# A change to a kernel

A Trainium2 kernel in Tile for eight cores. Each change is traced through the code before it is run; then its result is given, and at the end why.

## The reference

~~~python
import numpy as np
import jax
import jax.numpy as jnp
def _softmax(x, axis=-1):
    return jax.nn.softmax(x, axis=axis)
def _gelu(x):
    return jax.nn.gelu(x, approximate=True)
def _silu(x):
    return jax.nn.silu(x)
def _sigmoid(x):
    return jax.nn.sigmoid(x)
def _layernorm(x, axis=-1, eps=1e-05):
    m = jnp.mean(x, axis=axis, keepdims=True)
    v = jnp.var(x, axis=axis, keepdims=True)
    return (x - m) / jnp.sqrt(v + eps)
def _scatter_add(tgt, idx, src, axis=0):
    return tgt.at[idx].add(src)
def _segment_sum(src, seg, n):
    return jax.ops.segment_sum(src, seg, n)
kernel_name = 'mk_adj_preln_d2_adj_r2_b9e55c'
def setup_float32(seed: int=0):
    np.random.seed(seed)
    _w = jnp.asarray
    def _rec_inputs():
        import jax
        import jax.numpy as jnp
        _gk = jax.random.key(0)
        x = 0.0001732 + 1 * jax.random.normal(jax.random.fold_in(_gk, 1), (5120, 64), jnp.float32)
        _w = (1.0 + jnp.arange(5120, dtype=jnp.float32)) ** (-0.5)
        _w = _w / _w.mean()
        _pij = jnp.clip(0.00078125 * _w[:, None] * _w[None, :], 0.0, 1.0)
        _a = jax.random.uniform(jax.random.fold_in(_gk, 2), (5120, 5120)) < _pij
        _af = _a.astype(jnp.float32)
        _af = _af * jax.random.uniform(jax.random.fold_in(_gk, 3), (5120, 5120), jnp.float32, 0.05, 0.02)
        adj = _af
        return (x, adj)
    x, adj = _rec_inputs()
    def _L0_gnn_setup():
        import jax, jax.numpy as jnp
        import numpy as np
        N_USERS = 2048
        N_ITEMS = 3072
        EMB = 64
        LN_EPS = 1e-05
        key = jax.random.key(0)
        ks = jax.random.split(key, 10)
        N = N_USERS + N_ITEMS
        ego = jax.random.normal(ks[0], (N, EMB), jnp.float32)
        adj = (jax.random.uniform(ks[1], (N, N), jnp.float32) < 0.01).astype(jnp.float32) * 0.02
        xav = float(np.sqrt(6.0 / (EMB + EMB)))
        W_u = jax.random.uniform(ks[2], (EMB, EMB), jnp.float32, -xav, xav)
        W_i = jax.random.uniform(ks[3], (EMB, EMB), jnp.float32, -xav, xav)
        diag_u = jax.random.uniform(ks[4], (N_USERS,), jnp.float32, 0.99, 1.01)
        diag_i = jax.random.uniform(ks[5], (N_ITEMS,), jnp.float32, 0.99, 1.01)
        par_u = jax.random.uniform(ks[6], (2,), jnp.float32, 0.0, 0.99)
        par_i = jax.random.uniform(ks[7], (2,), jnp.float32, 0.0, 0.99)
        ln_gamma = jnp.ones((EMB,), jnp.float32)
        ln_beta = jnp.zeros((EMB,), jnp.float32)
        return {'ego_embeddings': ego, 'adj': adj, 'W_u': W_u, 'diag_u': diag_u, 'par_u': par_u, 'W_i': W_i, 'diag_i': diag_i, 'par_i': par_i, 'ln_gamma': ln_gamma, 'ln_beta': ln_beta}
    _L0_gnn_all = _L0_gnn_setup()
    _L0_gnn_in = {k: v for k, v in _L0_gnn_all.items() if k in ('W_u', 'diag_u', 'par_u', 'W_i', 'diag_i', 'par_i', 'ln_gamma', 'ln_beta')}
    del _L0_gnn_all
    def _L1_gnn_setup():
        import jax, jax.numpy as jnp
        import numpy as np
        N = 8192
        F_IN = 64
        F_OUT = 64
        key = jax.random.key(0)
        k1, k2, k3 = jax.random.split(key, 3)
        features = jax.random.normal(k1, (N, F_IN), dtype=jnp.float32)
        adj = jax.random.uniform(k2, (N, N), dtype=jnp.float32)
        W = jax.random.normal(k3, (F_OUT, 2 * F_IN), dtype=jnp.float32)
        return {'features': features, 'adj': adj, 'W': W}
    _L1_gnn_all = _L1_gnn_setup()
    _L1_gnn_in = {k: v for k, v in _L1_gnn_all.items() if k in ('W',)}
    del _L1_gnn_all
    return {'x': x, 'adj': adj, 'L0_gnn_W_u': _L0_gnn_in['W_u'], 'L0_gnn_diag_u': _L0_gnn_in['diag_u'], 'L0_gnn_par_u': _L0_gnn_in['par_u'], 'L0_gnn_W_i': _L0_gnn_in['W_i'], 'L0_gnn_diag_i': _L0_gnn_in['diag_i'], 'L0_gnn_par_i': _L0_gnn_in['par_i'], 'L0_gnn_ln_gamma': _L0_gnn_in['ln_gamma'], 'L0_gnn_ln_beta': _L0_gnn_in['ln_beta'], 'L1_gnn_W': _L1_gnn_in['W']}
def reference_float32(x, adj, L0_gnn_W_u, L0_gnn_diag_u, L0_gnn_par_u, L0_gnn_W_i, L0_gnn_diag_i, L0_gnn_par_i, L0_gnn_ln_gamma, L0_gnn_ln_beta, L1_gnn_W):
    import jax
    import jax.numpy as jnp
    def _L0_gnn_ref(ego_embeddings, adj, W_u, diag_u, par_u, W_i, diag_i, par_i, ln_gamma, ln_beta):
        import jax, jax.numpy as jnp
        import numpy as np
        N_USERS = 2048
        N_ITEMS = 3072
        EMB = 64
        LN_EPS = 1e-05
        nu = diag_u.shape[0]
        res = ego_embeddings
        ego_u = ego_embeddings[:nu]
        ego_i = ego_embeddings[nu:]
        u = par_u[0] * par_u[1] * (diag_u[:, None] * ego_u @ W_u) + ego_u
        i = par_i[0] * par_i[1] * (diag_i[:, None] * ego_i @ W_i) + ego_i
        e = jnp.concatenate([u, i], axis=0)
        h = adj @ (adj.T @ e)
        mu = jnp.mean(h, axis=-1, keepdims=True)
        var = jnp.var(h, axis=-1, keepdims=True)
        out = (h - mu) * jax.lax.rsqrt(var + LN_EPS) * ln_gamma + ln_beta + res
        return out
    def _L1_gnn_ref(features, adj, W):
        import jax, jax.numpy as jnp
        import numpy as np
        N = 8192
        F_IN = 64
        F_OUT = 64
        neigh = jnp.matmul(adj, features)
        deg = jnp.sum(adj, axis=1, keepdims=True) + 1.0
        neigh = neigh / deg
        data = jnp.concatenate([features, neigh], axis=-1)
        return jnp.matmul(data, W.T)
    h = jnp.maximum(_layernorm(x, axis=-1), 0.0)
    x = x + _L0_gnn_ref(h, adj, L0_gnn_W_u, L0_gnn_diag_u, L0_gnn_par_u, L0_gnn_W_i, L0_gnn_diag_i, L0_gnn_par_i, L0_gnn_ln_gamma, L0_gnn_ln_beta)
    h = jnp.maximum(_layernorm(x, axis=-1), 0.0)
    x = x + _L1_gnn_ref(h, adj, L1_gnn_W)
    return x
_drawn_inputs = setup_float32
def setup_float32(seed=0):
    import zlib
    import numpy as np
    out = dict(_drawn_inputs(seed))
    spreads = {'L0_gnn_ln_gamma': (1.0, 0.2), 'L0_gnn_ln_beta': (0.0, 0.1)}
    factors = {'L0_gnn_diag_u': 8.0, 'L0_gnn_W_i': 3.483, 'L0_gnn_diag_i': 8.0}
    for name, (base, spread) in spreads.items():
        noise = np.random.default_rng([zlib.crc32(name.encode()), seed]).standard_normal(out[name].shape)
        drawn = base * np.exp(spread * noise) if base else spread * noise
        out[name] = jnp.asarray(drawn.astype(out[name].dtype))
    for name, factor in factors.items():
        out[name] = (out[name] * factor).astype(out[name].dtype)
    return out
def setup_inputs():
    return {k: jnp.asarray(v).astype(jnp.bfloat16) for k, v in setup_float32(0).items()}
def reference(**inputs):
    out = reference_float32(**{k: v.astype(jnp.float32) for k, v in inputs.items()})
    return jax.tree.map(lambda v: v.astype(jnp.bfloat16), out)
~~~

## The kernel

This version passes the check below. Lines that stand in the diff are not repeated here, as marked.

~~~python
import concourse.bass as bass
from concourse import mybir
from concourse.masks import make_identity
BF = mybir.dt.bfloat16
F32 = mybir.dt.float32
ALU = mybir.AluOpType
ACTF = mybir.ActivationFunctionType
AX = mybir.AxisListType
GROUPS = [list(range(8))]
# ... lines 10 to 22 stand in the diff
        tc.psum_pool(name="ps", bufs=1) as ps,
# ... lines 24 to 256 stand in the diff
~~~

## The check

Each version is built for the chip and then run in the instruction-level simulator with its race detector on. The run must end, and the outputs must be finite and agree with the reference within bounds. A version can fail by a data race, a semaphore race, a deadlock, NaN or inf, wrong values, a read of memory that it has not written, or a refusal by the build. The simulator fills memory that was never written with NaN and refuses most reads of bytes that still belong to an earlier tile. Tile gives a tile its slot at its first write; tiles of one tag take their slots in the order in which the code first writes them, while other ready work may be reordered; a deadlock over slots is found when the kernel is built.

## Change 1, to the kernel above

~~~diff
--- before.py
+++ after.py
@@ -10,13 +10,56 @@
 P = 128
 NT = 40
 EPS = 1e-5
+LAT = {("PE", "PE"): 0.0, ("DVE", "DVE"): 0.13, ("ACT", "ACT"): 0.05}
+class Plan:
+    def __init__(self):
+        self.ops = []
+    def op(self, engs, deps, fn, prio=0.0, ready=0.0, banks=None, frees=None):
+        o = dict(engs=engs, deps=[d for d in deps if d is not None], fn=fn, prio=prio, ready=ready,
+                 banks=banks, frees=frees, i=len(self.ops))
+        self.ops.append(o)
+        return o
+    def run(self, banks):
+        free = {"PE": 0.0, "DVE": 0.0, "ACT": 0.0}
+        pool = {b: 0.0 for b in banks}
+        left = list(self.ops)
+        while left:
+            best = None
+            for o in left:
+                if any("end" not in d for d in o["deps"]):
+                    continue
+                if o["banks"] and not pool:
+                    continue
+                for eng, dur in o["engs"]:
+                    t = max([o["ready"]] + [d["end"] + LAT.get((d["eng"], eng), 0.18 if eng != "NET" else 0.0)
+                                            for d in o["deps"]])
+                    if o["banks"]:
+                        t = max(t, min(pool.values()))
+                    t = max(t, free.get(eng, 0.0))
+                    flex = dur if len(o["engs"]) > 1 else 0.0
+                    key = (t + flex * 0.5, o["prio"], o["i"])
+                    if best is None or key < best[0]:
+                        best = (key, o, eng, t, dur)
+            _, o, eng, t, dur = best
+            o["eng"], o["start"], o["end"] = eng, t, t + dur
+            if eng in free:
+                free[eng] = t + dur
+            if o["banks"]:
+                b = min(pool, key=pool.get)
+                del pool[b]
+                o["bank"] = b
+            if o["frees"]:
+                pool[o["frees"]["bank"]] = t + dur + 0.18
+            left.remove(o)
+        for o in sorted(self.ops, key=lambda o: o["start"]):
+            o["fn"](o)
 def input_shard_spec():
     mesh = ("core_a", "core_b", "hbm")
     return {"adj": (None, mesh), "x": (mesh, None)}
 def kernel(tc, ins, outs):
     nc = tc.nc
     adj, x, out = ins["adj"], ins["x"], outs[0]
-    PE = mybir.EngineType.PE
+    ET = mybir.EngineType
     with (
         tc.sbuf_pool(name="sb", bufs=1) as sb,
         tc.sbuf_pool(name="wk", bufs=3) as wk,
@@ -24,233 +67,322 @@
     ):
         def bank(i, shape, dt, name):
             return ps.tile(shape, dt, offset=i * 2048, name=name)
+        pl = Plan()
+        V, S, T_ = nc.vector, nc.scalar, nc.tensor
+        dep = mybir.DependencyInfo(mybir.DependencyClass.Sync, mybir.DependencyReason.DATA)
         xo = sb.tile([P, 5, 64], BF, name="xo")
-        nc.sync.dma_start(out=xo[:], in_=x.rearrange("(k p) f -> p k f", p=P))
-        nat = sb.tile([P, NT, 640], BF, name="nat")
-        src = adj.rearrange("(j p) n -> p j n", p=P)
-        edges = [0, 1, 2, 4, 8, 12, 16, 20, 24, 28, 32, 36, 38, 40]
-        for a, b in zip(edges, edges[1:]):
-            nc.sync.dma_start(out=nat[:, a:b], in_=src[:, a:b])
-        dg = sb.tile([NT, P], BF, name="dg")
-        nc.scalar.dma_start(out=dg[0:16], in_=ins["L0_gnn_diag_u"].rearrange("(j p) -> j p", p=P))
-        nc.scalar.dma_start(out=dg[16:40], in_=ins["L0_gnn_diag_i"].rearrange("(j p) -> j p", p=P))
+        nc.sync.dma_start(out=xo[:], in_=x.rearrange("(p k) f -> p k f", p=P))
+        nat = sb.tile([P, 8, 5, 640], BF, name="nat")
+        src = adj.rearrange("(s p k) n -> p s k n", s=8, p=P)
+        def load(j):
+            return nc.sync.dma_start(out=nat[:, j // 5, j % 5], in_=src[:, j // 5, j % 5])
+        NE = 14
+        for j in range(NE):
+            load(j)
+        par = sb.tile([P, 2], BF, name="par")
         wui = sb.tile([P, 64], BF, name="wui")
-        nc.scalar.dma_start(out=wui[0:64], in_=ins["L0_gnn_W_u"][:, :])
-        nc.scalar.dma_start(out=wui[64:128], in_=ins["L0_gnn_W_i"][:, :])
-        par = sb.tile([P, 2], BF, name="par")
-        nc.scalar.dma_start(out=par[0:64], in_=ins["L0_gnn_par_u"][:].partition_broadcast(64))
-        nc.scalar.dma_start(out=par[64:128], in_=ins["L0_gnn_par_i"][:].partition_broadcast(64))
-        w1 = sb.tile([64, P], BF, name="w1")
-        nc.scalar.dma_start(out=w1[:], in_=ins["L1_gnn_W"][:, :])
-        gam = sb.tile([P, 64], BF, name="gam")
-        nc.scalar.dma_start(out=gam[:], in_=ins["L0_gnn_ln_gamma"][:].partition_broadcast(P))
-        bet = sb.tile([P, 64], BF, name="bet")
-        nc.scalar.dma_start(out=bet[:], in_=ins["L0_gnn_ln_beta"][:].partition_broadcast(P))
+        S.dma_start(out=par[0:64], in_=ins["L0_gnn_par_u"][:].partition_broadcast(64))
+        S.dma_start(out=par[64:128], in_=ins["L0_gnn_par_i"][:].partition_broadcast(64))
+        S.dma_start(out=wui[0:64], in_=ins["L0_gnn_W_u"][:, :])
+        S.dma_start(out=wui[64:128], in_=ins["L0_gnn_W_i"][:, :])
+        S.preload_act_table(ACTF.Sqrt)
+        dg = sb.tile([8, 640], BF, name="dg")
+        du, di = ins["L0_gnn_diag_u"], ins["L0_gnn_diag_i"]
+        nc.gpsimd.dma_start(out=dg[0:3, :], in_=du[0:1920].rearrange("(j p) -> j p", j=3))
+        nc.gpsimd.dma_start(out=dg[3:4, 0:128], in_=du[1920:2048].rearrange("(j p) -> j p", j=1))
+        nc.gpsimd.dma_start(out=dg[3:4, 128:640], in_=di[0:512].rearrange("(j p) -> j p", j=1))
+        nc.gpsimd.dma_start(out=dg[4:8, :], in_=di[512:3072].rearrange("(j p) -> j p", j=4))
         idb = sb.tile([P, P], BF, name="idb")
         make_identity(nc, idb[:])
+        mask = sb.tile([P, 2, 5, 8], F32, name="mask")
+        nc.gpsimd.memset(mask[:], 1.0)
+        nc.gpsimd.affine_select(out=mask[:, 0], in_=mask[:, 0], compare_op=ALU.is_gt, fill=0.0, base=2048,
+                                pattern=[[-1, 5], [-640, 8]], channel_multiplier=-5)
+        nc.gpsimd.affine_select(out=mask[:, 1], in_=mask[:, 1], compare_op=ALU.is_ge, fill=0.0, base=-2048,
+                                pattern=[[1, 5], [640, 8]], channel_multiplier=5)
+        w1 = sb.tile([64, P], BF, name="w1")
+        nc.gpsimd.dma_start(out=w1[:], in_=ins["L1_gnn_W"][:, :])
+        gam = sb.tile([P, 64], BF, name="gam")
+        nc.gpsimd.dma_start(out=gam[:], in_=ins["L0_gnn_ln_gamma"][:].partition_broadcast(P))
+        bet = sb.tile([P, 64], BF, name="bet")
+        nc.gpsimd.dma_start(out=bet[:], in_=ins["L0_gnn_ln_beta"][:].partition_broadcast(P))
+        w1t = sb.tile([P, P], BF, name="w1t")
+        nc.gpsimd.memset(w1t[:], 0.0)
+        tb = sb.tile([P, 5, 65], BF, name="tb")
+        nc.gpsimd.memset(tb[:, :, 64:65], 1.0)
+        u = sb.tile([P, 5, P], BF, name="u")
+        nc.gpsimd.memset(u[:], 0.0)
         epst = sb.tile([P, 1], F32, name="epst")
-        nc.vector.memset(epst[:], EPS)
+        V.memset(epst[:], EPS)
         adjT = sb.tile([P, NT, 5, P], BF, name="adjT")
         eall = sb.tile([P, 8, 5, 64], BF, name="eall")
         rcv1 = [sb.tile([P, 8, 65], BF, name=f"rcv1_{b}") for b in range(5)]
         rcv2 = [sb.tile([P, 8, 64], BF, name=f"rcv2_{b}") for b in range(5)]
         fin = [sb.tile([P, 8, 64], BF, name=f"fin_{b}") for b in range(5)]
-        pid = nc.vector.partition_id()
-        with tc.manual_schedule(engines={PE}):
-            setup = bank(1, [P, 1024], BF, "setup")
-            nc.tensor.transpose(setup[:, 0:NT], dg[:], idb[0:NT, 0:NT])
-            nc.tensor.transpose(setup[0:64, 64:128], w1[:, 0:64], idb[0:64, 0:64])
-            nc.tensor.transpose(setup[0:64, 128:192], w1[:, 64:128], idb[0:64, 0:64])
-            mu = sb.tile([P, 2, NT], F32, name="mu")
-            nc.vector.memset(mu[:], 0.0)
-            nc.vector.tensor_copy(mu[:, 0, 0:16], setup[:, 0:16])
-            nc.vector.tensor_copy(mu[:, 1, 16:40], setup[:, 16:40])
-            muo = sb.tile([P, 2, 5], F32, name="muo")
-            nc.vector.tensor_copy(muo[:], mu[:, :, bass.ds(pid * 5, 5)])
-            w1t = sb.tile([P, P], BF, name="w1t")
-            nc.vector.memset(w1t[:], 0.0)
-            nc.vector.tensor_copy(w1t[0:64, :], setup[0:64, 64:192])
-            pp = sb.tile([P, 1], F32, name="pp")
-            nc.vector.tensor_mul(pp[:], par[:, 0:1], par[:, 1:2])
-            wf = sb.tile([P, 64], F32, name="wf")
-            wsum = sb.tile([P, 1], F32, name="wsum")
-            nc.vector.tensor_scalar(wf[:], wui[:], pp[:], None, ALU.mult)
-            nc.vector.reduce_sum(wsum[:], wf[:], AX.X)
-            nc.vector.tensor_scalar(wsum[:], wsum[:], 1.0 / 64, None, ALU.mult)
-            wc = sb.tile([P, 64], BF, name="wc")
-            nc.vector.tensor_scalar(wc[:], wf[:], wsum[:], None, ALU.subtract)
+        pid = V.partition_id()
+        bufs = [eall, *rcv1, *rcv2, *fin]
+        with (
+            tc.manual_schedule(engines={ET.PE, ET.DVE, ET.Activation}),
+            tc.collective(replica_groups=GROUPS, shared_outs=[t[:] for t in bufs], sems=16) as cc,
+        ):
+            def send(dst, srct, sem, **kw):
+                inc = cc.remote_dma_broadcast_einops(dst, srct, remote_sem=cc.sems[sem], **kw)
+                cc.wait_inc(cc.sems[sem], inc, acquire=[dst])
+            def dve(dur, deps, fn, **kw):
+                return pl.op([("DVE", dur)], deps, lambda o: fn(), **kw)
+            def act(dur, deps, fn, **kw):
+                return pl.op([("ACT", dur)], deps, lambda o: fn(), **kw)
+            def pe(dur, deps, fn, **kw):
+                return pl.op([("PE", dur)], deps, lambda o: fn(), **kw)
+            def net(dur, deps, fn, **kw):
+                return pl.op([("NET", dur)], deps, lambda o: fn(), **kw)
             def bc(ap):
                 return ap.unsqueeze(2).to_broadcast([P, 5, 64])
-            s0 = sb.tile([P, 5], F32, name="s0")
-            nc.vector.reduce_sum(s0[:], xo[:], AX.X)
-            nc.vector.tensor_scalar(s0[:], s0[:], 1.0 / 64, None, ALU.mult)
+            pp = sb.tile([P, 1], F32, name="pp")
+            wf = sb.tile([P, 64], F32, name="wf")
+            wsum = sb.tile([P, 2], F32, name="wsum")
+            wc = sb.tile([P, 64], BF, name="wc")
+            w_1 = dve(0.07, [], lambda: V.tensor_mul(pp[:], par[:, 0:1], par[:, 1:2]), ready=3.6)
+            w_2 = act(0.3, [w_1], lambda: S.activation(wf[:], wui[:], ACTF.Copy, scale=pp[:],
+                                                       accum_out=wsum[:, 0:1]), ready=4.2)
+            w_3 = act(0.2, [w_2], lambda: S.mul(wsum[:, 1:2], wsum[:, 0:1], -1.0 / 64))
+            w_4 = act(0.2, [w_3], lambda: S.activation(wc[:], wf[:], ACTF.Identity, bias=wsum[:, 1:2]))
+            setup = bank(0, [P, 1024], BF, "setup")
+            mu = sb.tile([P, 2, 5, 8], F32, name="mu")
+            muo = sb.tile([P, 2, 5], F32, name="muo")
+            dgT = setup[:, 0:40].rearrange("p (k r) -> p k r", k=5)
+            def f_dg():
+                for k in range(5):
+                    T_.transpose(dgT[:, k, :], dg[:].rearrange("r (p k) -> r k p", k=5)[:, k, :], idb[0:8, 0:8])
+            d_1 = pe(0.3, [], f_dg, ready=4.0)
+            d_2 = dve(0.15, [d_1], lambda: V.tensor_mul(
+                mu[:], mask[:], dgT.unsqueeze(1).to_broadcast([P, 2, 5, 8])))
+            d_3 = dve(0.1, [d_2], lambda: V.tensor_copy(muo[:], mu[:, :, :, bass.ds(pid, 1)].rearrange(
+                "p t k o -> p t (k o)")))
+            bs = sb.tile([P, 5, 6], F32, name="bs")
+            mv = sb.tile([P, 5, 2], F32, name="mv")
+            sd = sb.tile([P, 5], F32, name="sd")
+            r0 = sb.tile([P, 5], F32, name="r0")
             xm = sb.tile([P, 5, 64], F32, name="xm")
-            nc.vector.tensor_sub(xm[:], xo[:], bc(s0[:]))
-            sq = sb.tile([P, 5, 64], F32, name="sq")
-            nc.scalar.activation(sq[:], xm[:], ACTF.Square)
-            v0 = sb.tile([P, 5], F32, name="v0")
-            nc.vector.reduce_sum(v0[:], sq[:], AX.X)
-            nc.scalar.activation(v0[:], v0[:], ACTF.Sqrt, bias=epst[:], scale=1.0 / 64)
-            r0 = sb.tile([P, 5], F32, name="r0")
-            nc.vector.reciprocal(r0[:], v0[:])
+            rm = sb.tile([P, 2, 5], F32, name="rm")
+            hd = sb.tile([P, 5, 2, 64], BF, name="hd")
             ego = sb.tile([P, 5, 64], F32, name="ego")
-            nc.vector.scalar_tensor_tensor(ego[:], xm[:], 0.0, bc(r0[:]), ALU.max, ALU.mult)
-            hd = sb.tile([P, 5, 2, 64], BF, name="hd")
-            for t in range(2):
-                nc.vector.tensor_mul(hd[:, :, t, :], ego[:], bc(muo[:, t, :]))
             em0 = sb.tile([P, 5], F32, name="em0")
-            nc.vector.reduce_sum(em0[:], ego[:], AX.X)
-            nc.vector.tensor_scalar(em0[:], em0[:], 1.0 / 64, None, ALU.mult)
             egoc = sb.tile([P, 5, 64], F32, name="egoc")
-            nc.vector.tensor_sub(egoc[:], ego[:], bc(em0[:]))
+            def f_bs():
+                for k in range(5):
+                    V.bn_stats(bs[:, k, :], xo[:, k, :])
+            def f_ba():
+                for k in range(5):
+                    V.bn_aggr(mv[:, k, :], bs[:, k, :])
+            def f_hd(eng, t):
+                eng.scalar_tensor_tensor(hd[:, :, t, :], xm[:], 0.0, bc(rm[:, t, :]), ALU.max, ALU.mult)
+            l_1 = dve(0.65, [], f_bs, ready=2.3, prio=-9)
+            l_2 = dve(0.4, [l_1], f_ba, prio=-9)
+            l_3 = act(0.2, [l_2], lambda: S.activation(sd[:], mv[:, :, 1], ACTF.Sqrt, bias=epst[:]), prio=-9)
+            l_4 = dve(0.4, [l_2], lambda: V.tensor_sub(xm[:], xo[:], bc(mv[:, :, 0])), prio=-9)
+            l_5 = dve(0.1, [l_3], lambda: V.reciprocal(r0[:], sd[:]), prio=-9)
+            l_6 = dve(0.1, [l_5, d_3], lambda: V.tensor_mul(
+                rm[:], muo[:], r0[:].unsqueeze(1).to_broadcast([P, 2, 5])), prio=-9)
+            l_7 = dve(0.4, [l_6, l_4], lambda: f_hd(V, 0), prio=-9)
+            l_7b = dve(0.4, [l_6, l_4], lambda: f_hd(V, 1), prio=-9)
+            l_8 = dve(0.4, [l_5, l_4], lambda: V.scalar_tensor_tensor(
+                ego[:], xm[:], 0.0, bc(r0[:]), ALU.max, ALU.mult), prio=-5)
+            l_9 = dve(0.4, [l_8], lambda: V.reduce_sum(em0[:], ego[:], AX.X), prio=-5)
+            l_10 = dve(0.4, [l_9], lambda: V.scalar_tensor_tensor(
+                egoc[:], bc(em0[:]), -1.0 / 64, ego[:], ALU.mult, ALU.add), prio=-5)
+            eT = bank(7, [P, 5, P], BF, "eT")
+            eTs = sb.tile([P, 5, P], BF, name="eTs")
+            eo = sb.tile([P, 5, 64], BF, name="eo")
+            em = bank(0, [P, 5, 64], F32, "em")
+            def f_eT():
+                for k in range(5):
+                    T_.transpose(eT[:, k, :], hd[:, k].rearrange("p t f -> p (t f)"), idb[:])
+            def f_em():
+                for k in range(5):
+                    T_.matmul(em[:, k, :], lhsT=eTs[:, k, :], rhs=wc[:], start=(k == 0), stop=True,
+                              skip_group_check=True)
+            st_eo = {}
+            def f_eo():
+                st_eo["i"] = V.tensor_add(eo[:], em[:], egoc[:])
+            def f_eg():
+                send(eall[:], eo[:], 15, repeat="R p k f -> S p R k f")
+                for j in range(NE, NT):
+                    ld = load(j)
+                    if j == NE:
+                        tc.add_manual_dep(ld.ins, st_eo["i"].ins.name, dep,
+                                          reason="the gather takes the DMA engines first")
+            e_1 = pe(0.3, [l_7, l_7b], f_eT, prio=-9)
+            e_2 = [dve(0.25, [e_1], lambda: V.tensor_copy(eTs[:, 0:3], eT[:, 0:3]), prio=-9),
+                   act(0.27, [e_1], lambda: S.copy(eTs[:, 3:5], eT[:, 3:5]), prio=-9)]
+            e_3 = pe(0.2, [*e_2, w_4, d_2], f_em, prio=-9)
+            e_4 = dve(0.4, [e_3, l_10], f_eo, prio=-9)
+            e_5 = net(2.75, [e_4], f_eg)
+            ta = bank(6, [P, 5, 64], F32, "ta")
+            def arrive(j):
+                return 2.75 + 0.497 * j + (1.9 if j >= NE else 0.0)
+            ptile = {}
+            def f_t(o, j):
+                pt = ptile[j] = bank(o["bank"], [P, 5, P], BF, f"pt{j}")
+                for k in range(5):
+                    T_.transpose(pt[:, k, :], nat[:, j // 5, j % 5, k * P:(k + 1) * P], idb[:])
+            def f_tc(o, j):
+                if o["eng"] == "DVE":
+                    V.tensor_copy(adjT[:, j], ptile[j][:])
+                else:
+                    S.copy(adjT[:, j], ptile[j][:])
+            na = [0]
+            def f_a(j):
+                for k in range(5):
+                    T_.matmul(ta[:, k, :], lhsT=nat[:, j // 5, j % 5, k * P:(k + 1) * P], rhs=eall[:, j // 5, j % 5, :],
+                              start=(na[0] == 0 and k == 0), stop=(na[0] == NT - 1), skip_group_check=True)
+                na[0] += 1
+            evac, a_ops = {}, []
+            for j in range(NT):
+                t_op = pl.op([("PE", 0.31)], [], lambda o, j=j: f_t(o, j), ready=arrive(j), banks=True,
+                             prio=50 + (10 if j % 5 == 4 else 0))
+                evac[j] = pl.op([("DVE", 0.4), ("ACT", 0.58)], [t_op], lambda o, j=j: f_tc(o, j), prio=10, frees=t_op)
+                a_ops.append(pe(0.16, [e_5], lambda j=j: f_a(j), ready=arrive(j), prio=20))
             base = sb.tile([P, 5, 64], F32, name="base")
-            nc.gpsimd.tensor_add(base[:], ego[:], xo[:])
-            nc.gpsimd.tensor_add(base[:], base[:], bet[:].unsqueeze(1).to_broadcast([P, 5, 64]))
-            ta = bank(6, [P, 5, 64], F32, "ta")
-            def trans(j):
-                pt = bank(2 + j % 4, [P, 5, P], BF, f"pt{j}")
-                for k in range(5):
-                    nc.tensor.transpose(pt[:, k, :], nat[:, j, k * P:(k + 1) * P], idb[:])
-                if j % 5 in (1, 3):
-                    nc.scalar.copy(adjT[:, j], pt[:])
-                else:
-                    nc.vector.tensor_copy(adjT[:, j], pt[:])
-            def stage_a(j):
-                for k in range(5):
-                    nc.tensor.matmul(
-                        ta[:, k, :], lhsT=nat[:, j, k * P:(k + 1) * P], rhs=eall[:, j // 5, j % 5, :],
-                        start=(j == 0 and k == 0), stop=(j == NT - 1), skip_group_check=True)
-            for j in range(8):
-                trans(j)
-            eT = bank(7, [P, 5, P], BF, "eT")
-            for k in range(5):
-                nc.tensor.transpose(eT[:, k, :], hd[:, k].rearrange("p t f -> p (t f)"), idb[:])
-            eTs = sb.tile([P, 5, P], BF, name="eTs")
-            nc.vector.tensor_copy(eTs[:], eT[:])
-            em = bank(0, [P, 5, 64], F32, "em")
-            for k in range(5):
-                nc.tensor.matmul(em[:, k, :], lhsT=eTs[:, k, :], rhs=wc[:], start=(k == 0), stop=True,
-                                 skip_group_check=True)
-            eo = sb.tile([P, 5, 64], BF, name="eo")
-            nc.vector.tensor_add(eo[:], em[:], egoc[:])
-            with tc.collective(replica_groups=GROUPS, shared_outs=[eall[:]], sems=1) as cc:
-                inc = cc.remote_dma_broadcast_einops(
-                    eall[:], eo[:], remote_sem=cc.sems[0], repeat="R p k f -> S p R k f")
-                cc.wait_inc(cc.sems[0], inc, acquire=[eall[:]])
-            na = 0
-            for j in range(8, NT):
-                trans(j)
-                if j >= 16:
-                    for _ in range(2):
-                        if na < j:
-                            stage_a(na)
-                            na += 1
-            while na < NT:
-                stage_a(na)
-                na += 1
-            tb = sb.tile([P, 5, 65], BF, name="tb")
-            nc.vector.memset(tb[:, :, 64:65], 1.0)
-            nc.vector.tensor_copy(tb[:, :, 0:64], ta[:])
+            def f_base():
+                nc.gpsimd.tensor_add(base[:], ego[:], xo[:])
+                nc.gpsimd.tensor_add(base[:], base[:], bet[:].unsqueeze(1).to_broadcast([P, 5, 64]))
+            def f_w1():
+                T_.transpose(eT[0:64, 0, 0:64], w1[:, 0:64], idb[0:64, 0:64])
+                T_.transpose(eT[0:64, 0, 64:128], w1[:, 64:128], idb[0:64, 0:64])
+            net(0.0, [l_8, e_5], f_base)
+            q_1 = pe(0.1, [e_5], f_w1, prio=15)
+            q_2 = act(0.2, [q_1], lambda: S.copy(w1t[0:64, :], eT[0:64, 0, :]), prio=12)
+            t_1 = [dve(0.26, a_ops, lambda: V.tensor_copy(tb[:, 0:3, 0:64], ta[:, 0:3]), prio=-5),
+                   act(0.16, a_ops, lambda: S.copy(tb[:, 3:5, 0:64], ta[:, 3:5]), prio=-5)]
             x2 = sb.tile([P, 5, 64], F32, name="x2")
             y0 = sb.tile([P, 5, 64], F32, name="y0")
             rdeg = sb.tile([P, 5], F32, name="rdeg")
-            u = sb.tile([P, 5, P], BF, name="u")
-            nc.gpsimd.memset(u[:], 0.0)
             g = sb.tile([P, 5, 64], BF, name="g")
             y = sb.tile([P, 5, 64], BF, name="y")
-            def stage_b(b):
-                hs = sb.tile([P, 8, 65], BF, name=f"hs{b}")
-                for half in range(2):
-                    hp = bank(4 + 2 * (b % 2) + half, [P, 4, 65], F32, f"hp{b}_{half}")
-                    for q in range(4):
-                        j = 5 * (4 * half + q) + b
-                        for k in range(5):
-                            nc.tensor.matmul(hp[:, q, :], lhsT=adjT[:, j, k, :], rhs=tb[:, k, :],
-                                             start=(q == 0 and k == 0), stop=(k == 4), skip_group_check=True)
-                    if half:
-                        nc.scalar.copy(hs[:, 4:8, :], hp[:])
-                    else:
-                        nc.vector.tensor_copy(hs[:, 0:4, :], hp[:])
-                return hs
-            def chunk_reduce(b):
-                cb = bank(b % 3, [P, 512], F32, f"cb{b}")
+            hps, hss = {}, {}
+            def f_b(b, s):
+                half, q = divmod(s, 4)
+                if q == 0:
+                    hps[b, half] = bank((7, 6, 4, 5)[(2 * b + half) % 4], [P, 4, 65], F32, f"hp{b}_{half}")
+                for k in range(5):
+                    T_.matmul(hps[b, half][:, q, :], lhsT=adjT[:, 5 * s + b, k, :], rhs=tb[:, k, :],
+                              start=(q == 0 and k == 0), stop=(k == 4), skip_group_check=True)
+            def f_hs(b, half):
+                if half == 0:
+                    hss[b] = sb.tile([P, 8, 65], BF, name=f"hs{b}")
+                    V.tensor_copy(hss[b][:, 0:4, :], hps[b, 0][:])
+                else:
+                    S.copy(hss[b][:, 4:8, :], hps[b, 1][:])
+            def f_bsend(b):
+                send(rcv1[b][:], hss[b][:], b, rearrange="R p S f -> S p R f")
+            bn, b_units, b_evac = {}, [], {}
+            for b in range(5):
+                units = []
                 for s in range(8):
-                    nc.tensor.matmul(cb[:, 0:65], lhsT=idb[:], rhs=rcv1[b][:, s, :], start=(s == 0), stop=(s == 7))
-                return cb
-            def chunk_ln(b, cb):
-                st = wk.tile([P, 8], F32, name="st")
+                    d = [*t_1, evac[5 * s + b]]
+                    if b >= 2:
+                        d.append(b_evac[b - 2, s // 4])
+                    units.append(pe(0.165, d, lambda b=b, s=s: f_b(b, s), prio=100 + b))
+                b_evac[b, 0] = dve(0.34, units[0:4], lambda b=b: f_hs(b, 0), prio=-4)
+                b_evac[b, 1] = act(0.27, units[4:8], lambda b=b: f_hs(b, 1), prio=-4)
+                bn[b] = net(1.7, [b_evac[b, 0], b_evac[b, 1]], lambda b=b: f_bsend(b))
+                b_units += units
+            cbs, sts, uss, zs = {}, {}, {}, {}
+            def f_r(b):
+                cb = cbs[b] = bank(b % 3, [P, 512], F32, f"cb{b}")
+                sts[b] = sb.tile([P, 24], F32, name=f"st{b}")
+                zs[b] = sb.tile([P, 64], F32, name=f"z{b}")
+                uss[b] = sb.tile([P, P], BF, name=f"us{b}")
+                for s in range(8):
+                    T_.matmul(cb[:, 0:65], lhsT=idb[:], rhs=rcv1[b][:, s, :], start=(s == 0), stop=(s == 7))
+            def f_sq(b):
                 junk = wk.tile([P, 64], F32, name="junk")
-                nc.scalar.activation(junk[:], cb[:, 0:64], ACTF.Square, accum_out=st[:, 0:1])
-                nc.scalar.activation(st[:, 1:2], st[:, 0:1], ACTF.Sqrt, bias=epst[:], scale=1.0 / 64)
-                nc.vector.reciprocal(st[:, 2:3], st[:, 1:2])
-                z = wk.tile([P, 64], F32, name="z")
-                nc.vector.scalar_tensor_tensor(z[:], cb[:, 0:64], st[:, 2:3], gam[:], ALU.mult, ALU.mult)
-                nc.vector.scalar_tensor_tensor(x2[:, b], z[:], 1.0, base[:, b], ALU.mult, ALU.add,
-                                               accum_out=st[:, 3:4])
-                nc.vector.tensor_scalar(st[:, 4:5], st[:, 3:4], -1.0 / 64, None, ALU.mult)
-                nc.vector.tensor_scalar(u[:, b, 0:64], x2[:, b], st[:, 4:5], 0.0, ALU.add, ALU.max)
-                junk2 = wk.tile([P, 64], F32, name="junk2")
-                nc.scalar.activation(junk2[:], x2[:, b], ACTF.Square, bias=st[:, 4:5], accum_out=st[:, 5:6])
-                nc.scalar.activation(st[:, 6:7], st[:, 5:6], ACTF.Sqrt, bias=epst[:], scale=1.0 / 64)
-                nc.vector.reciprocal(st[:, 7:8], st[:, 6:7])
-                nc.vector.tensor_scalar(rdeg[:, b:b + 1], cb[:, 64:65], 1.0, None, ALU.add)
-                nc.vector.reciprocal(rdeg[:, b:b + 1], rdeg[:, b:b + 1])
-                return st
-            def chunk_t(b, cb):
-                uT = cb[:, 256:320].bitcast(BF)
-                nc.tensor.transpose(uT, u[:, b], idb[:])
-                us = wk.tile([P, P], BF, name="us")
-                nc.vector.tensor_copy(us[:], uT)
-                return us
-            def chunk_g(b, cb, us, st):
-                nc.tensor.matmul(cb[:, 128:256], lhsT=us[:], rhs=w1t[:], start=True, stop=True)
-                nc.scalar.activation(g[:, b], cb[:, 192:256], ACTF.Copy, scale=st[:, 7:8])
-                nc.vector.scalar_tensor_tensor(y0[:, b], cb[:, 128:192], st[:, 7:8], x2[:, b], ALU.mult, ALU.add)
-            acc = {}
-            def stage_c(b, ks):
+                S.activation(junk[:], cbs[b][:, 0:64], ACTF.Square, accum_out=sts[b][:, 0:1])
+            def f_sd(b):
+                S.activation(sts[b][:, 1:2], sts[b][:, 0:1], ACTF.Sqrt, bias=epst[:], scale=1.0 / 64)
+            def f_z(b):
+                V.scalar_tensor_tensor(zs[b][:], cbs[b][:, 0:64], sts[b][:, 2:3], gam[:], ALU.mult, ALU.mult)
+            def f_x2(b):
+                V.tensor_add(x2[:, b], zs[b][:], base[:, b])
+            def f_sd2(b):
+                S.activation(sts[b][:, 12:13], sts[b][:, 11:12], ACTF.Sqrt, bias=epst[:])
+            def f_u(b):
+                V.tensor_scalar(u[:, b, 0:64], x2[:, b], sts[b][:, 10:11], 0.0, ALU.subtract, ALU.max)
+            def f_uT(b):
+                T_.transpose(cbs[b][:, 256:320].bitcast(BF), u[:, b], idb[:])
+            def f_us(b):
+                V.tensor_copy(uss[b][:], cbs[b][:, 256:320].bitcast(BF))
+            def f_g(b):
+                T_.matmul(cbs[b][:, 128:256], lhsT=uss[b][:], rhs=w1t[:], start=True, stop=True)
+            def f_gs(b):
+                V.tensor_scalar(g[:, b], cbs[b][:, 192:256], sts[b][:, 13:14], None, ALU.mult)
+            def f_y0(b):
+                V.scalar_tensor_tensor(y0[:, b], cbs[b][:, 128:192], sts[b][:, 13:14], x2[:, b], ALU.mult, ALU.add)
+            def f_rd(b):
+                V.tensor_scalar(sts[b][:, 14:15], cbs[b][:, 64:65], 1.0, None, ALU.add)
+                V.reciprocal(rdeg[:, b:b + 1], sts[b][:, 14:15])
+            gs, done = {}, {}
+            for b in range(5):
+                r = pe(0.27, [bn[b], *done.get(b - 3, [])], lambda b=b: f_r(b), prio=10 + b)
+                a1 = act(0.2, [r], lambda b=b: f_sq(b), prio=b)
+                a2 = act(0.2, [a1], lambda b=b: f_sd(b), prio=b)
+                a3 = dve(0.07, [a2], lambda b=b: V.reciprocal(sts[b][:, 2:3], sts[b][:, 1:2]), prio=b)
+                a4 = dve(0.2, [a3], lambda b=b: f_z(b), prio=b)
+                a5 = dve(0.14, [a4], lambda b=b: f_x2(b), prio=b)
+                a6 = dve(0.13, [a5], lambda b=b: V.bn_stats(sts[b][:, 4:10], x2[:, b]), prio=b)
+                a7 = dve(0.07, [a6], lambda b=b: V.bn_aggr(sts[b][:, 10:12], sts[b][:, 4:10]), prio=b)
+                a8 = act(0.2, [a7], lambda b=b: f_sd2(b), prio=b)
+                a9 = dve(0.16, [a7], lambda b=b: f_u(b), prio=b)
+                a10 = pe(0.07, [a9], lambda b=b: f_uT(b), prio=b)
+                a11 = dve(0.13, [a10], lambda b=b: f_us(b), prio=b)
+                a12 = dve(0.07, [a8], lambda b=b: V.reciprocal(sts[b][:, 13:14], sts[b][:, 12:13]), prio=b)
+                a13 = pe(0.07, [a11, q_2], lambda b=b: f_g(b), prio=b)
+                gs[b] = dve(0.13, [a13, a12], lambda b=b: f_gs(b), prio=b)
+                a15 = dve(0.2, [a13, a12], lambda b=b: f_y0(b), prio=30 + b)
+                a16 = dve(0.27, [r], lambda b=b: f_rd(b), prio=40 + b)
+                done[b] = [gs[b], a15, a16]
+            acc, nss = {}, {}
+            def f_c(b, k, s):
                 if b not in acc:
                     acc[b] = bank(3 + b, [P, 8, 64], F32, f"acc{b}")
+                T_.matmul(acc[b][:, s, :], lhsT=adjT[:, 5 * s + b, k, :], rhs=g[:, k, :],
+                          start=(s == 0 and k == 0), stop=(k == 4), skip_group_check=True)
+            def f_ns(b, half):
+                if half == 0:
+                    V.tensor_copy(nss[b][:, 0:4], acc[b][:, 0:4])
+                else:
+                    S.copy(nss[b][:, 4:8], acc[b][:, 4:8])
+            def f_csend(b):
+                send(rcv2[b][:], nss[b][:], 5 + b, rearrange="R p S f -> S p R f")
+            order = [(b, k) for k in range(3) for b in range(5)] + [(0, 3), (1, 3), (2, 3), (0, 4), (1, 4), (2, 4)]
+            order += [(3, 3), (3, 4), (4, 3), (4, 4)]
+            c_units = {b: [] for b in range(5)}
+            for n, (b, k) in enumerate(order):
+                prev = c_units[b][-8:]
                 for s in range(8):
-                    j = 5 * s + b
-                    for k in ks:
-                        nc.tensor.matmul(acc[b][:, s, :], lhsT=adjT[:, j, k, :], rhs=g[:, k, :],
-                                         start=(s == 0 and k == 0), stop=(k == 4), skip_group_check=True)
-            with tc.collective(replica_groups=GROUPS, shared_outs=[r[:] for r in rcv1], sems=5) as cc:
-                for b in range(5):
-                    hs = stage_b(b)
-                    inc = cc.remote_dma_broadcast_einops(
-                        rcv1[b][:], hs[:], remote_sem=cc.sems[b], rearrange="R p S f -> S p R f")
-                    cc.wait_inc(cc.sems[b], inc, acquire=[rcv1[b][:]])
-            cbs, sts = {}, {}
-            def chunk_all(b):
-                cb = chunk_reduce(b)
-                st = chunk_ln(b, cb)
-                us = chunk_t(b, cb)
-                chunk_g(b, cb, us, st)
-            for b in range(4):
-                chunk_all(b)
-            for k in range(2):
-                for b in range(5):
-                    stage_c(b, [k])
-            chunk_all(4)
-            with tc.collective(replica_groups=GROUPS, shared_outs=[r[:] for r in rcv2], sems=5) as cc:
-                for b in range(5):
-                    stage_c(b, [2, 3, 4])
-                    ns = sb.tile([P, 8, 64], BF, name=f"ns{b}")
-                    nc.vector.tensor_copy(ns[:, 0:4], acc[b][:, 0:4])
-                    nc.scalar.copy(ns[:, 4:8], acc[b][:, 4:8])
-                    inc = cc.remote_dma_broadcast_einops(
-                        rcv2[b][:], ns[:], remote_sem=cc.sems[b], rearrange="R p S f -> S p R f")
-                    cc.wait_inc(cc.sems[b], inc, acquire=[rcv2[b][:]])
-            with tc.collective(replica_groups=GROUPS, shared_outs=[r[:] for r in fin], sems=5) as cc:
-                for b in range(5):
-                    nr = bank(b % 3, [P, 64], F32, f"nr{b}")
-                    for s in range(8):
-                        nc.tensor.matmul(nr[:], lhsT=idb[:], rhs=rcv2[b][:, s, :], start=(s == 0), stop=(s == 7))
-                    nc.vector.scalar_tensor_tensor(y[:, b], nr[:], rdeg[:, b:b + 1], y0[:, b], ALU.mult, ALU.add)
-                    inc = cc.remote_dma_broadcast_einops(
-                        fin[b][:], y[:, b], remote_sem=cc.sems[b], repeat="R p f -> S p R f")
-                    cc.wait_inc(cc.sems[b], inc, acquire=[fin[b][:]])
-            ov = out.rearrange("(r k p) f -> k p r f", k=5, p=P)
+                    d = [gs[k], *([prev[s]] if k else [*b_units, *b_evac.values()])]
+                    c_units[b].append(pe(0.033, d, lambda b=b, k=k, s=s: f_c(b, k, s), prio=200 + n))
+            ov = out.rearrange("(r p k) f -> k p r f", r=8, p=P)
             for b in range(5):
+                nss[b] = sb.tile([P, 8, 64], BF, name=f"ns{b}")
+            nrs = {}
+            def f_nr(b):
+                nrs[b] = bank(b % 3, [P, 64], F32, f"nr{b}")
+                for s in range(8):
+                    T_.matmul(nrs[b][:], lhsT=idb[:], rhs=rcv2[b][:, s, :], start=(s == 0), stop=(s == 7))
+            def f_y(b):
+                V.scalar_tensor_tensor(y[:, b], nrs[b][:], rdeg[:, b:b + 1], y0[:, b], ALU.mult, ALU.add)
+            def f_out(b):
+                send(fin[b][:], y[:, b], 10 + b, repeat="R p f -> S p R f")
                 nc.sync.dma_start(out=ov[b], in_=fin[b][:])
+            ys = {}
+            for b in range(5):
+                e1 = dve(0.34, c_units[b], lambda b=b: f_ns(b, 0), prio=-3)
+                e2 = act(0.27, c_units[b], lambda b=b: f_ns(b, 1), prio=-3)
+                n1 = net(1.7, [e1, e2], lambda b=b: f_csend(b))
+                n2 = pe(0.27, [n1, *done[b], *done[3 if b == 0 else 4 if b == 1 else 4], *ys.get(b - 3, [])],
+                        lambda b=b: f_nr(b), prio=10 + b)
+                ys[b] = [dve(0.2, [n2], lambda b=b: f_y(b), prio=-2)]
+                net(1.7, ys[b], lambda b=b: f_out(b))
+            pl.run([1, 2, 3, 4, 5])
~~~

### Trace

1. The hunks, in order.
 - `LAT`, `class Plan`: a list scheduler; ops are emitted by `sorted(self.ops, key=lambda o: o["start"])`.
 - Row layout: `xo` goes from `"(k p) f"` to `"(p k) f"`; `nat` becomes `[P, 8, 5, 640]`, filled from `"(s p k) n -> p s k n"`.
 - `dg` becomes `[8, 640]`; `mask`, `mu` and `muo` are reshaped.
 - One `cc` with 16 semaphores replaces four collectives. PE, DVE and Activation are all in manual order.
 - Layer 0 prologue: `bn_stats`, `hd`, `eT` (bank 7), `em` (bank 0), `eo`.
 - Stage A: transposes in banks 1 to 5, `ta` in bank 6.
 - Stage B: `hp` in banks 7, 6, 4, 5; `rcv1`.
 - Chunk chain: `cb` in banks 0 to 2, per-chunk `st`, `z`, `us`.
 - Stage C: `acc` in banks 3 to 7, `g`, `rcv2`; then `nr`, `fin` and output by `"(r p k) f -> k p r f"`.

2. Does the emitted order put each writer before its reader? An op starts at least at `d["end"]` of each dep, and every dep in a dep list has positive duration, so sorting by start keeps dependents later. `f_base` has no listed reader, yet `f_x2` reads `base`. `f_base` is placed at the end of `e_5`, while `f_x2` follows stage A, stage B and a send, so its write is emitted first.

3. Late loads. `f_eg` emits `load(j)` for 14 to 39 at the start of `e_5`. Their transposes are ready at `2.75 + 0.497*14 + 1.9` = 11.6 at the earliest. The prologue ends near 7: `d_1` at 4.0, `hd` near 5.3, `eo` near 7. Stage A ops depend on `e_5`. The loads are emitted before both kinds of reader.

4. Semaphores. The indices are 15 for `eall`, 0 to 4 for `rcv1`, 5 to 9 for `rcv2` and 10 to 14 for `fin`: sixteen uses, sixteen semaphores, each used once. No two sends share a count. Each destination is written by one send per core, and nothing uses it before that.

5. Banks 6 and 7 at the turn to stage B. Could `hp0_0` take bank 7 while `f_w1` still needs `eT`? `q_1` is ready at the end of `e_5` with prio 15, ahead of the stage A matmuls at 20, and `q_2` follows it. `f_b` needs `t_1`, which needs all 40 stage A ops; the last arrives at 2.75 + 19.383 + 1.9 = 24.03. Both `eT` users are emitted long before. `ta` in bank 6 is read only by `t_1`, a dep of every `f_b`.

6. Banks 4 and 5: `hp1_0` depends only on `evac[5s+1]`. Stage A for 39 is ready at 24.03, its transpose follows at prio 60, and then its evacuation. `f_b(0, *)` at prio 100 ranks behind the transposes and takes 8 × 0.165 = 1.32, so `hp1_0` likely starts after every `pt` access has been emitted. Chunks 2 to 4 carry `b_evac[b - 2, s // 4]`.

7. Banks 0 to 2 and 3 to 7 at the end. `cb3` waits for `done[0]`, and `cb4` for `done[1]`. `nr0` waits for `done[3]`, `nr1` and `nr2` for `done[4]`, and `nr3` and `nr4` for `ys[0]` and `ys[1]`. `acc` ops wait for all `b_units` and `b_evac`. In `acc`, only s=0, k=0 has `start`; the Trainium skill's page on PSUM states that this clears the bits of the whole bank, so the other seven column groups overwrite first and accumulate next. `prev[s]` keeps k ascending. The groups use disjoint columns.

8. The diagonal. Row r, column 5p + k of `dg` is node 640r + 5p + k. Row 3 holds 1920 to 2047 from `du`, then 512 items. `mask[:, 0]` is one where 2048 − 5p − k − 640r > 0, and `mask[:, 1]` is its complement. `muo` takes r = `pid`. This agrees with `xo`, where partition p, slot k is local node 5p + k. In `mu`, one tensor input is in PSUM and one in SBUF, which VectorE allows.

9. Stage A indices. `nat[p, s, k2, n]` is `adj[640s + 5p + k2, n]`, and `eall[p, s, k2]` is the same node from core s. The contraction over p matches. The lhsT slice is `k * P:(k + 1) * P`, so `ta[c, k]` is local column 128k + c.

10. Stage B indices. `f_t` uses the same slice, so `adjT[c, j, k, p]` is `adj[640s + 5p + b, 128k + c]` with j = 5s + b. `tb[c, k]` is a copy of `ta[c, k]`, also column 128k + c. The contraction matches, and the output at partition p, chunk b is node 5p + b, in line with `base[:, b]`. Layer 0 is right, and so is the degree from the ones column.

11. Stage C indices. `lhsT=adjT[:, 5 * s + b, k, :], rhs=g[:, k, :]` contracts partition c, slot k. The left side is local column 128k + c. What is `g[c, k]`? `f_gs` makes it from `cbs[k]`, whose row c comes from `us`, the transpose of `u[:, k]`, from `x2[:, k]`: node 5c + k by step 10. At c=0, k=0 both are node 0. At c=1, k=0 the matrix column is 1 while the feature is node 5. At c=64, k=2 it is column 320 against node 322. At c=127, k=4 both are 639. Almost every neighbour is replaced by another node of the same core.

12. Does a line undo it? The removed code read `x` as `"(k p) f"`, where slot k, partition p was 128k + p, equal to the column slice. Here only row layouts changed. The column index of `src` stays natural, `input_shard_spec` still splits the columns in blocks of 640, and no column slice of `nat` has step 5. Nothing between `f_gs` and `f_c` permutes `g`. The suspicion stands.

13. Size of the error. A row has about four edges on average (`0.00078125 * 5120`), each near 0.05. Projected features vary by about 5 per node, as 64 relu values meet unit-normal weights. Swapping neighbours moves an output by roughly 0.4 to 0.6 where outputs have a spread near 6: some 7 to 9 per cent, well above bfloat16 rounding. All values stay finite.

14. Remaining new operands. The 8-column bf16 transposes into `setup` have unit step, even length and starts at multiples of 16 bytes, the form in which the Trainium skill's page on PSUM says each element lands at its own address. `u`, `w1t` and the ones of `tb` are set by gpsimd memsets before use. `bass.ds(pid, 1)` followed by `(k o)` merges a dim of size 1; nothing printed shows a refusal.

15. Weighing. The order, bank and semaphore checks closed, so the run should end. The stage C mismatch is certain on every schedule and affects nearly all rows with neighbours. The forecast is finite but wrong output; the residual doubt is the unprinted tolerance and a possible builder refusal.

Verdict before the run: it gives wrong values (chance of passing: 9 in 100).

### Result

The version gave wrong values.

~~~text
AssertionError: relative error 8.589971e-02 > 2e-2
assert 0.0858997120595427 < 0.02
~~~

## Trying a fix

Step 11 found this fault; the relative error of 0.0859 against 0.02 falls in the 7 to 9 per cent of step 13. The slices of `nat` in `f_t` and `f_a` must put column 5c + k at partition c, slot k; changing only `f_t` would break stage B against `ta`.

~~~diff
--- before.py
+++ after.py
@@ -226,5 +226,5 @@
                 pt = ptile[j] = bank(o["bank"], [P, 5, P], BF, f"pt{j}")
                 for k in range(5):
-                    T_.transpose(pt[:, k, :], nat[:, j // 5, j % 5, k * P:(k + 1) * P], idb[:])
+                    T_.transpose(pt[:, k, :], nat[:, j // 5, j % 5].rearrange("p (c k) -> p k c", k=5)[:, k, :], idb[:])
             def f_tc(o, j):
                 if o["eng"] == "DVE":
@@ -235,5 +235,6 @@
             def f_a(j):
                 for k in range(5):
-                    T_.matmul(ta[:, k, :], lhsT=nat[:, j // 5, j % 5, k * P:(k + 1) * P], rhs=eall[:, j // 5, j % 5, :],
+                    T_.matmul(ta[:, k, :], lhsT=nat[:, j // 5, j % 5].rearrange("p (c k) -> p k c", k=5)[:, k, :],
+                              rhs=eall[:, j // 5, j % 5, :],
                               start=(na[0] == 0 and k == 0), stop=(na[0] == NT - 1), skip_group_check=True)
                 na[0] += 1
~~~

Both readers of `nat` now take columns k, k + 5, up to k + 635, so `ta`, `tb` and `adjT` hold column 5c + k and stage C meets `g[c, k]` of the same node. Stage B stays consistent, and no order, bank or count changes. The new risk is a step of 5 in the stationary operand of `f_a`; `f_dg` already transposes through the same view. A second small error under the first is possible but unlikely, since the size matched. Chance of passing: 92 in 100.

The patched version passed the check.

The run confirms that reading the columns of `nat` with a step of 5 in `f_t` and `f_a` brings the outputs within the bound, though the patched version was not run on a chip. The patch cures the fault, adds no order and gives up no part of the change. The two edits were tested only together. Reading `x` as `"(k p) f"` again would also touch the mask, `adj` rows and output, and undo the new layout.

## Why change 1 failed

The rule comes from the code: both operands of a matmul must enumerate the contracted index alike. Layer 0 escaped because `ta` and `adjT` shared their column slices. The original kernel was safe because it read `x` as `"(k p) f -> p k f"`, node 128k + p, equal to its column slices. A chip would compute the same wrong sums.

The trace in hindsight. The forecast was right. Steps 11 and 12 decided it: they followed `g` back to its node, set it against the matrix column, and found no line that permutes either.

Step 6 is false in "`hp1_0` depends only on `evac[5s+1]`": `d = [*t_1, evac[5 * s + b]]` lists the two `t_1` copies as well, as step 5 itself had said; its conclusion is unaffected. Step 1 is false in "`mask`, `mu` and `muo` are reshaped": `mask` is new and `muo` stays `[P, 2, 5]`; only `mu` changes shape. Step 3 puts `eo` too early: from `d_1` at 4.0 the printed durations and latencies start `e_4` at 7.5 or later and end it at 7.9 or later, which is still before 11.6.

The result settles step 15's two doubts: the build accepted the kernel, and the tolerance was 2e-2. The patched version also passes under the same plan of ops, which agrees with the trace's closed checks on order, banks and semaphores.

To carry over. When a change relabels which node sits at a partition and slot, check each matmul that contracts over that index: the slice of the matrix and the other operand must name the same node at the same place, tried with an index such as c=1, k=0.
